# A change to a kernel

A Trainium2 kernel in Tile for eight cores. Each change is traced through the code before it is run; then its result is given, and at the end why.

## The inputs

From the reference program:

~~~python
kernel_name = 'mk_seq_postln_d1_jaxref_r8_3449e5'
~~~

The reference program's inputs, by name, type and shape, before any split over the cores:

~~~text
L0_attn_x: bfloat16 [2, 1024, 256]
L0_attn_Wq: bfloat16 [256, 256]
L0_attn_Wk: bfloat16 [256, 64]
L0_attn_Wv: bfloat16 [256, 64]
L0_attn_Wo: bfloat16 [256, 256]
L0_ffn_router_w: bfloat16 [8, 256]
L0_ffn_gate_up_proj: bfloat16 [8, 256, 1024]
L0_ffn_down_proj: bfloat16 [8, 512, 256]
L0_ffn_shared_gate_w: bfloat16 [256, 512]
L0_ffn_shared_up_w: bfloat16 [256, 512]
L0_ffn_shared_down_w: bfloat16 [512, 256]
~~~

## The kernel

This version passes the check below.

~~~python
from contextlib import ExitStack
import ml_dtypes
import numpy as np
import concourse.bass as bass
import concourse.tile as tile
from concourse import mybir
from concourse.replica_groups import get_cc_xor_peer_info
BF = mybir.dt.bfloat16
F32 = mybir.dt.float32
U32 = mybir.dt.uint32
I32 = mybir.dt.int32
OP = mybir.AluOpType
AF = mybir.ActivationFunctionType
AX = mybir.AxisListType
ET = mybir.EngineType
SLOPES = [2.0 ** (-0.5 * (i + 1)) for i in range(4)]
PAIRS = [
    [(0, 0, 128), (1, 0, 128)],
    [(2, 0, 128), (3, 0, 128)],
    [(1, 1, 128), (0, 1, 96)],
    [(2, 1, 128), (3, 1, 128)],
    [(3, 2, 128), (2, 2, 64)],
]
CAP = 64
QK2 = 6300.0
def input_shard_spec():
    return {"L0_attn_x": ("core_a", None, None)}
def _bf(a):
    return a.astype(ml_dtypes.bfloat16).astype(np.float64)
def _consts():
    c = np.zeros((8, 128, 32), np.float32)
    p = np.arange(128, dtype=np.float64)
    c[:, :, 0] = (np.arange(8) % 4 != 0).astype(np.float32)[:, None]
    c[:, :, 1] = 256.0 * (np.arange(8) % 4)[:, None] + p
    c[:, :, 2] = 1e-5
    c[:, :, 5:7] = -0.5
    c[:, :, 8:16] = 8.0 - np.arange(8)
    for g in range(4):
        c[:, 32 * g + 16 : 32 * g + 18, 3:5] = 1.0
        c[:, 32 * g + 18, 4] = -512.0 * SLOPES[g]
        c[:, 32 * g : 32 * g + 16, 16 + g] = 1.0
    return c
def _ktab():
    k = np.zeros((128, 512), np.float64)
    col = np.arange(512, dtype=np.float64)
    for g in range(4):
        v = 4.0 * SLOPES[g] * (col - 320)
        k[32 * g + 16] = _bf(v)
        k[32 * g + 17] = v - _bf(v)
        k[32 * g + 18] = 1.0
    return k.astype(ml_dtypes.bfloat16)
class _Slots:
    def __init__(self, pool, places):
        self.pool, self.places, self.n = pool, places, 0
    def tile(self, shape, dtype, name, tag):
        at = self.places[self.n % len(self.places)]
        self.n += 1
        return self.pool.tile(shape, dtype, name=f"{name}{tag}{self.n}", offset=at)
def kernel(tc, ins, outs):
    nc = tc.nc
    x = ins["L0_attn_x"]
    out = outs[0]
    V, S, G, T = nc.vector, nc.scalar, nc.gpsimd, nc.tensor
    cdram = nc.inline_tensor(_consts(), name="kconst")
    kdram = nc.inline_tensor(_ktab(), name="kbias")
    with ExitStack() as stack:
        P = stack.enter_context(tc.sbuf_pool(name="sb", bufs=1))
        W = stack.enter_context(tc.sbuf_pool(name="wk", bufs=3))
        PP = stack.enter_context(tc.psum_pool(name="ps", bufs=1))
        PS, PO, PM = _Slots(PP, (0, 4096)), _Slots(PP, (8192, 10240)), _Slots(PP, (12288, 14336))
        stack.enter_context(tc.manual_schedule(engines={ET.PE, ET.Activation, ET.DVE, ET.Pool, ET.SP}))
        wq = P.tile([128, 2, 256], BF, name="wq")
        wk = P.tile([128, 2, 64], BF, name="wk")
        wv = P.tile([128, 2, 64], BF, name="wv")
        wo = P.tile([128, 2, 256], BF, name="wo")
        rw = P.tile([8, 256], BF, name="rw")
        sgw = P.tile([128, 2, 512], BF, name="sgw")
        suw = P.tile([128, 2, 512], BF, name="suw")
        sdw = P.tile([128, 4, 256], BF, name="sdw")
        gu = P.tile([128, 8, 2, 1024], BF, name="gu")
        dn = P.tile([128, 8, 4, 256], BF, name="dn")
        xo = P.tile([128, 2, 256], BF, name="xo")
        xh = P.tile([128, 2, 256], BF, name="xh")
        cst = P.tile([128, 32], F32, name="cst")
        ktab = P.tile([128, 512], BF, name="ktab")
        kn = lambda ap: ap.rearrange("(n p) d -> p n d", p=128)
        nc.scalar.dma_start(out=wk[:], in_=kn(ins["L0_attn_Wk"]))
        nc.scalar.dma_start(out=wq[:], in_=kn(ins["L0_attn_Wq"]))
        nc.scalar.dma_start(out=ktab[:], in_=kdram[:, :])
        S.preload_act_table_set("exp_and_others")
        pid_sp = nc.sync.partition_id()
        r_sp = nc.sync.snap(pid_sp % 4)
        nc.sync.dma_start(out=xo[:], in_=kn(x[0, bass.ds(r_sp * 256, 256), :]))
        nc.sync.dma_start(out=cst[:], in_=cdram[bass.ds(pid_sp, 1)].rearrange("o p f -> (o p) f"))
        nc.sync.dma_start(out=xh[:], in_=kn(x[0, bass.ds(((r_sp + 3) % 4) * 256, 256), :]))
        nc.sync.dma_start(out=wv[:], in_=kn(ins["L0_attn_Wv"]))
        nc.sync.dma_start(out=wo[:], in_=kn(ins["L0_attn_Wo"]))
        nc.sync.dma_start(out=rw[:], in_=ins["L0_ffn_router_w"][:, :])
        nc.sync.dma_start(out=sgw[:], in_=kn(ins["L0_ffn_shared_gate_w"]))
        nc.sync.dma_start(out=suw[:], in_=kn(ins["L0_ffn_shared_up_w"]))
        nc.sync.dma_start(out=sdw[:], in_=kn(ins["L0_ffn_shared_down_w"]))
        for e in range(8):
            nc.sync.dma_start(out=gu[:, e], in_=kn(ins["L0_ffn_gate_up_proj"][e]))
            nc.sync.dma_start(out=dn[:, e], in_=kn(ins["L0_ffn_down_proj"][e]))
        ident = P.tile([128, 128], BF, name="ident")
        tri = P.tile([128, 128], BF, name="tri")
        upx = P.tile([128, 128], BF, name="upx")
        onesb = P.tile([128, 128], BF, name="onesb")
        G.memset(onesb[:], 1.0)
        G.affine_select(out=ident[:], in_=onesb[:], pattern=[[-1, 128]], compare_op=OP.is_equal, fill=0.0, base=0, channel_multiplier=1)
        G.affine_select(out=upx[:], in_=onesb[:], pattern=[[1, 128]], compare_op=OP.is_gt, fill=0.0, base=0, channel_multiplier=-1)
        G.affine_select(out=tri[:], in_=onesb[:], pattern=[[1, 128]], compare_op=OP.is_ge, fill=0.0, base=0, channel_multiplier=-1)
        io512 = P.tile([128, 512], BF, name="io512")
        G.iota(io512[:], pattern=[[1, 512]], base=-256, channel_multiplier=0, allow_small_or_imprecise_dtypes=True)
        eoff = P.tile([128, 8], BF, name="eoff")
        G.iota(eoff[:], pattern=[[CAP, 8]], base=-256, channel_multiplier=0, allow_small_or_imprecise_dtypes=True)
        junk = P.tile([128, 512], BF, name="junk")
        wqp = P.tile([128, 2, 4, 4, 32], BF, name="wqp")
        wkp = P.tile([128, 2, 4, 32], BF, name="wkp")
        wva = P.tile([128, 2, 4, 17], BF, name="wva")
        xT = P.tile([128, 2, 512], BF, name="xT")
        V.memset(junk[:].bitcast(U32), 0)
        V.memset(wkp[:].rearrange("p k g d -> p (k g d)").bitcast(U32), 0)
        V.memset(wqp[:].rearrange("p k j g d -> p (k j g d)").bitcast(U32), 0)
        V.memset(wva[:], 0.0)
        def warm(n, w=512):
            jp = PM.tile([128, 512], F32, name="jp", tag="m")
            for _ in range(n):
                T.matmul(jp[:, 0:w], onesb[:], junk[:, 0:w], start=True, stop=True)
        warm(7)
        V.tensor_copy(wkp[:, :, :, 0:16], wk[:].rearrange("p k (g d) -> p k g d", g=4))
        for k in range(2):
            V.tensor_copy(wqp[:, k, :, :, 0:16], wq[:, k, :].rearrange("p (g j d) -> p j g d", g=4, j=4))
        tps = []
        for xx in (xo, xh):
            tp = PO.tile([128, 2, 256], BF, name="tp", tag="o")
            for h in range(2):
                for n in range(2):
                    T.transpose(tp[:, h, n * 128 : n * 128 + 128], xx[:, n, h * 128 : h * 128 + 128], ident[:])
            tps.append(tp)
        V.tensor_copy(xT[:, :, 256:512], tps[0][:])
        S.copy(xT[:, :, 0:256], tps[1][:])
        kO = P.tile([128, 256], BF, name="kO")
        kH = P.tile([128, 256], BF, name="kH")
        qT = [P.tile([128, 4, 128], BF, name=f"qT{t}") for t in range(2)]
        def k_proj(pool, tag, lo):
            kps = pool.tile([128, 256], F32, name="kps", tag=tag)
            for k in range(2):
                T.matmul(kps[:], wkp[:, k].rearrange("p g d -> p (g d)"), xT[:, k, lo : lo + 256], start=k == 0, stop=k == 1)
            return kps
        def q_proj(pool, tag, t):
            qps = pool.tile([128, 4, 128], F32, name="qps", tag=tag)
            for j in range(4):
                for k in range(2):
                    T.matmul(qps[:, j, :], wqp[:, k, j].rearrange("p g d -> p (g d)"), xT[:, k, 256 + 128 * t : 384 + 128 * t], start=k == 0, stop=k == 1)
            return qps
        kps = k_proj(PM, "m", 256)
        V.tensor_tensor(kO[:], kps[:], ktab[:, 256:512], OP.add)
        qps = q_proj(PM, "m", 0)
        S.activation(qT[0][:], qps[:], AF.Identity, bias=cst[:, 3:4])
        rwT = P.tile([128, 2, 8], BF, name="rwT")
        rwc = P.tile([128, 2, 8], F32, name="rwc")
        rwp = P.tile([128, 2, 2, 8], BF, name="rwp")
        woT = P.tile([128, 2, 256], BF, name="woT")
        wrp = P.tile([128, 2, 2, 8], BF, name="wrp")
        def router_weights():
            rtp = PM.tile([128, 2, 8], BF, name="rtp", tag="m")
            for k in range(2):
                T.transpose(rtp[:, k, :], rw[:, k * 128 : k * 128 + 128], ident[0:8, 0:8])
            V.tensor_copy(rwT[:], rtp[:])
            wtp = PM.tile([128, 2, 256], BF, name="wtp", tag="m")
            for h in range(2):
                for n in range(2):
                    T.transpose(wtp[:, h, n * 128 : n * 128 + 128], wo[:, n, h * 128 : h * 128 + 128], ident[:])
            V.tensor_copy(woT[:], wtp[:])
            yield
            swp = PM.tile([128, 8], F32, name="swp", tag="m")
            for k in range(2):
                T.matmul(swp[:], onesb[:], rwT[:, k, :], start=k == 0, stop=k == 1)
            for k in range(2):
                V.scalar_tensor_tensor(rwc[:, k, :], swp[:], -1.0 / 256.0, rwT[:, k, :], OP.mult, OP.add)
            V.tensor_copy(rwp[:, 0], rwc[:])
            V.tensor_tensor(rwp[:, 1], rwc[:], rwp[:, 0], OP.subtract)
            yield
            wrs = PM.tile([128, 2, 8], F32, name="wrs", tag="m")
            for n in range(2):
                for h in range(2):
                    for w in range(2):
                        T.matmul(wrs[:, n, :], woT[:, h, n * 128 : n * 128 + 128], rwp[:, w, h, :], start=h + w == 0, stop=h + w == 2)
            V.tensor_copy(wrp[:, 0], wrs[:])
            V.tensor_tensor(wrp[:, 1], wrs[:], wrp[:, 0], OP.subtract)
            yield
        rwg = router_weights()
        kps = k_proj(PO, "o", 0)
        V.tensor_tensor(kH[:], kps[:], ktab[:, 0:256], OP.add)
        pts = {}
        first = [True, True]
        o = []
        o_bank = []
        vaH = P.tile([128, 2, 4, 17], BF, name="vaH")
        vaO = P.tile([128, 2, 4, 17], BF, name="vaO")
        G.memset(vaO[:], 1.0)
        G.tensor_copy(vaH[:], cst[:, 0:1, None, None].to_broadcast([128, 2, 4, 17]))
        def s_step(u):
            t, pr = divmod(u, 5)
            s = PS.tile([128, 1024], F32, name="s", tag="s")
            w = 0
            for g, d, nq in PAIRS[pr]:
                kb = 2 + t - d
                kk = (kH, kO)[kb // 2][32 * g : 32 * g + 32, (kb % 2) * 128 : (kb % 2) * 128 + 128]
                T.matmul(s[:, w : w + 4 * nq], kk, qT[t][32 * g : 32 * g + 32, :, 0:nq], start=True, stop=True)
                w += 4 * nq
            pt = W.tile([128, 1024], BF, name="pt", bufs=5)
            S.activation(pt[:, 0:w], s[:, 0:w], AF.Exp, scale=0.25)
            pts[u] = pt
        def mask(u):
            pv = pts[u][:].rearrange("p (n q) -> p n q", n=8)
            V.tensor_tensor(pv, pv, tri[:, None, :].to_broadcast([128, 8, 128]), OP.mult)
        def av_step(u):
            t, pr = divmod(u, 5)
            w = 0
            for g, d, nq in PAIRS[pr]:
                for j in range(4):
                    T.matmul(o[t][0:nq, 4 * g + j, :], pts[u][:, w : w + nq], (vaH, vaO)[(2 + t - d) // 2][:, (t - d) % 2, g, :], start=first[t], stop=pr == 4, skip_group_check=True)
                    first[t] = False
                    w += nq
        s_step(0)
        s_step(1)
        V.tensor_copy(wva[:, :, :, 0:16], wv[:].rearrange("p k (g d) -> p k g d", g=4))
        next(rwg)
        vps = PM.tile([128, 4, 4, 17], F32, name="vps", tag="m")
        for b in (2, 3, 0, 1):
            for k in range(2):
                T.matmul(vps[:, b].rearrange("p g d -> p (g d)"), xT[:, k, 128 * b : 128 * b + 128], wva[:, k].rearrange("p g d -> p (g d)"), start=k == 0, stop=k == 1)
        V.tensor_copy(vaO[:, :, :, 0:16], vps[:, 2:4, :, 0:16])
        s_step(2)
        qps = q_proj(PO, "o", 1)
        o_bank.append(PO.tile([128, 512], F32, name="o0", tag="o"))
        o.append(o_bank[0][:, 0:272].rearrange("p (h d) -> p h d", h=16))
        mask(0)
        V.tensor_scalar(qT[1][:], qps[:], cst[:, 4:5], None, OP.add)
        mask(1)
        V.tensor_scalar(vaH[:, :, :, 0:16], vps[:, 0:2, :, 0:16], cst[:, 0:1], None, OP.mult)
        o_bank.append(PO.tile([128, 512], F32, name="o1", tag="o"))
        o.append(o_bank[1][:, 0:272].rearrange("p (h d) -> p h d", h=16))
        strips = P.tile([128, 4], BF, name="strips")
        sqq = P.tile([128, 2, 512], BF, name="sqq")
        sqk = P.tile([128, 256], BF, name="sqk")
        G.tensor_copy(strips[:], cst[:, 16:20])
        G.tensor_tensor(sqk[:], kO[:], kO[:], OP.mult)
        for t in range(2):
            qf = qT[t][:].rearrange("p j q -> p (j q)")
            G.tensor_tensor(sqq[:, t, :], qf, qf, OP.mult)
        ev = [P.tile([128, 8, 256], BF, name=f"ev{t}") for t in range(2)]
        kall = P.tile([1, 8, 1], F32, name="kall")
        cc = stack.enter_context(
            tc.collective(replica_groups=[list(range(8))], shared_outs=[ev[0][:], ev[1][:], kall[:]], sems=7)
        )
        def logits_x(lg, t):
            for w in range(2):
                for k in range(2):
                    T.matmul(lg, xT[:, k, 256 + 128 * t : 384 + 128 * t], rwp[:, w, k, :], start=w + k == 0, stop=False)
        def logits_o(lg, oT):
            for w in range(2):
                for k in range(2):
                    T.matmul(lg, oT[:, k, :], wrp[:, w, k, :], start=False, stop=w + k == 2)
        st = P.tile([128, 2, V.BN_STATS_DIM], F32, name="st")
        mv = P.tile([128, 2, V.BN_AGGR_DIM], F32, name="mv")
        rs = [P.tile([128, 1], F32, name=f"rs{t}") for t in range(2)]
        nb = P.tile([128, 1], F32, name="nb")
        mx = [P.tile([128, 1], F32, name=f"mx{t}") for t in range(2)]
        mlg = [P.tile([128, 1], F32, name=f"mlg{t}") for t in range(2)]
        sc = [P.tile([128, 1], F32, name=f"sc{t}") for t in range(2)]
        oh = [P.tile([128, 8], BF, name=f"oh{t}") for t in range(2)]
        pos = [P.tile([128, 1], F32, name=f"pos{t}") for t in range(2)]
        pj = [P.tile([128, 8], F32, name=f"pj{t}") for t in range(2)]
        pm = [P.tile([128, 512], BF, name=f"pm{t}") for t in range(2)]
        x1b = [P.tile([128, 256], BF, name=f"x1b{t}") for t in range(2)]
        x1s = [P.tile([128, 256], BF, name=f"x1s{t}") for t in range(2)]
        x1T = [P.tile([128, 2, 128], BF, name=f"x1T{t}") for t in range(2)]
        rec = [P.tile([128, 16], F32, name=f"rec{t}") for t in range(2)]
        on = [P.tile([128, 16, 16], BF, name=f"on{t}") for t in range(2)]
        oT = [P.tile([128, 2, 128], BF, name=f"oT{t}") for t in range(2)]
        lgs, yps = {}, {}
        def rstd(dst, var):
            V.tensor_scalar(var, var, 1e-5, None, OP.add)
            G.tensor_tensor(dst, var, cst[:, 5:6], OP.pow)
        def c_rec(t):
            V.reciprocal(rec[t][:], o[t][:, :, 16])
        def c_on(t):
            V.tensor_tensor(on[t][:], o[t][:, :, 0:16], rec[t][:, :, None].to_broadcast([128, 16, 16]), OP.mult)
        def c_lgx(t):
            lgs[t] = PM.tile([128, 8], F32, name="lg", tag="m")
            logits_x(lgs[t][:], t)
        def c_res(t):
            yps[t] = PO.tile([128, 256], F32, name=f"yps{t}", tag="o")
            T.matmul(yps[t][:], ident[:], xo[:, t, :], start=True, stop=False)
        def c_T(t):
            otp = PM.tile([128, 2, 128], BF, name="otp", tag="m")
            onf = on[t][:].rearrange("p h d -> p (h d)")
            for k in range(2):
                T.transpose(otp[:, k, :], onf[:, k * 128 : k * 128 + 128], ident[:])
            V.tensor_copy(oT[t][:], otp[:])
        def c_mm(t):
            logits_o(lgs[t][:], oT[t])
            for k in range(2):
                T.matmul(yps[t][:], oT[t][:, k, :], wo[:, k, :], start=False, stop=k == 1)
            V.tensor_reduce(mx[t][:], lgs[t][:], AX.X, OP.max)
            V.tensor_tensor(oh[t][:], lgs[t][:], mx[t][:].to_broadcast([128, 8]), OP.is_ge)
            V.bn_stats(st[:, t, :], yps[t][:])
            V.tensor_scalar(mlg[t][:], mx[t][:], 0.5, None, OP.mult)
            if t:
                c_sc(0)
            V.bn_aggr(mv[:, t, :], st[:, t, :])
        def c_rs(t):
            rstd(rs[t][:], mv[:, t, 1:2])
        BANK = (0, 2048, 4096, 6144)
        pres = {}
        def c_pre(t):
            pres[t] = PM.tile([128, 8], F32, name="pre", tag="m") if t else PP.tile([128, 8], F32, name="pre0", offset=BANK[1])
            T.matmul(pres[t][:], onesb[0:1, :], eoff[0:1, :], start=True, stop=False)
            if t:
                T.matmul(pres[t][:], onesb[:], oh[0][:], start=False, stop=False)
            T.matmul(pres[t][:], upx[:], oh[t][:], start=False, stop=True)
        def c_pj(t):
            V.scalar_tensor_tensor(pj[t][:], pres[t][:], 1.0, oh[t][:], OP.mult, OP.mult, accum_out=pos[t][:])
        def c_pm(t):
            V.tensor_scalar(pm[t][:], io512[:], pos[t][:], None, OP.is_equal)
        def c_x1b(t):
            if t:
                V.tensor_scalar(x1b[t][:], yps[t][:], mv[:, t, 0:1], rs[t][:], OP.subtract, OP.mult)
            else:
                V.scalar_tensor_tensor(nb[:], mv[:, t, 0:1], -1.0, rs[t][:], OP.mult, OP.mult)
                S.activation(x1b[t][:], yps[t][:], AF.Identity, bias=nb[:], scale=rs[t][:])
        def c_sc(t):
            V.tensor_scalar(sc[t][:], sc[t][:], 0.5, 0.5, OP.mult, OP.add)
        def c_x1s(t):
            V.tensor_scalar(x1s[t][:], x1b[t][:], sc[t][:], None, OP.mult)
        def c_tanh(t):
            S.activation(sc[t][:], mlg[t][:], AF.Tanh, scale=rs[t][:])
        def c_x1T(t):
            xtp = PM.tile([128, 2, 128], BF, name="xtp", tag="m") if t else xtp0
            for k in range(2):
                T.transpose(xtp[:, k, :], x1b[t][:, k * 128 : k * 128 + 128], ident[:])
            (V.tensor_copy if t else S.copy)(x1T[t][:], xtp[:])
        shg, shu, sg, sa = {}, {}, {}, {}
        def sh_mm(t, name, w, bank, fs=range(4), into=None):
            ps = into or PP.tile([128, 4, 128], F32, name=f"{name}{t}", offset=BANK[bank])
            for f in fs:
                for k in range(2):
                    T.matmul(ps[:, f, :], w[:, k, f * 128 : f * 128 + 128], x1T[t][:, k, :], start=k == 0, stop=k == 1)
            return ps
        def sh_silu(t):
            sg[t] = W.tile([128, 4, 128], BF, name="sg")
            sa[t] = W.tile([128, 4, 128], BF, name="sa")
            S.activation(sg[t][:], shg[t][:], AF.Silu)
        def sh_mul(t):
            V.tensor_tensor(sa[t][:], shu[t][:], sg[t][:], OP.mult)
        ops = {}
        def sh_down(t):
            ops[t] = PO.tile([128, 256], F32, name=f"ops{t}", tag="o")
            T.matmul(ops[t][:], ident[:], x1b[t][:], start=True, stop=False, skip_group_check=True)
            for f in range(4):
                T.matmul(ops[t][:], sa[t][:, f, :], sdw[:, f, :], start=False, stop=False, skip_group_check=True)
        pmT = [P.tile([128, 4, 128], BF, name=f"pmT{t}") for t in range(2)]
        def pm_T(t, eng):
            ptp = PM.tile([128, 4, 128], BF, name="ptp", tag="m")
            for c in range(4):
                T.transpose(ptp[:, c, :], pm[t][:, c * 128 : c * 128 + 128], ident[:])
            eng(pmT[t][:], ptp[:])
        ys = [P.tile([128, 256], BF, name=f"ys{c}") for c in range(4)]
        eas = {}
        xsA = P.tile([128, 2, 128], BF, name="xsA")
        xsB = P.tile([128, 2, 384], BF, name="xsB")
        def gu_step(e, bank):
            gp = PM.tile([128, 2, 4, CAP], F32, name=f"gp{e}", tag="m") if bank is None else PP.tile([128, 2, 4, CAP], F32, name=f"gp{e}", offset=BANK[bank])
            for c in range(8):
                for k in range(2):
                    xk = xsA[:, k, e * CAP : e * CAP + CAP] if e < 2 else xsB[:, k, e * CAP - 128 : e * CAP - 64]
                    T.matmul(gp[:, c // 4, c % 4, :], gu[:, e, k, c * 128 : c * 128 + 128], xk, start=k == 0, stop=k == 1)
            eg = W.tile([128, 4, CAP], BF, name="eg")
            eas[e] = W.tile([128, 4, CAP], BF, name="ea", bufs=8)
            S.activation(eg[:], gp[:, 0], AF.Silu)
            V.tensor_tensor(eas[e][:], gp[:, 1], eg[:], OP.mult)
        def dn_step(pr, copy=S.copy):
            yp = PM.tile([128, 256], F32, name="yp", tag="m")
            for f in range(4):
                for el in range(2):
                    T.matmul(yp[el * 64 : el * 64 + 64, :], eas[2 * pr + el][:, f, :], dn[:, 2 * pr + el, f, :], start=f == 0, stop=f == 3, skip_group_check=True)
            copy(ys[pr][:], yp[:])
        def comb(c, t):
            T.matmul(ops[t][:], pmT[t][:, c, :], ys[c][:], start=False, stop=c == 3, skip_group_check=True)
        def fill_o(n, t=1):
            for _ in range(n):
                T.matmul(o_bank[t][:, 272:512], onesb[:], junk[:, 0:240], start=first[t], stop=False, skip_group_check=True)
        s_step(3)
        av_step(0)
        fill_o(3, 0)
        next(rwg)
        s_step(4)
        fill_o(2, 0)
        av_step(1)
        s_step(5)
        fill_o(1, 0)
        av_step(2)
        s_step(6)
        av_step(3)
        fill_o(1, 0)
        s_step(7)
        mask(5)
        next(rwg)
        av_step(4)
        c_rec(0)
        c_on(0)
        s_step(8)
        fill_o(2)
        c_lgx(0)
        av_step(5)
        fill_o(1)
        s_step(9)
        mask(6)
        S.preload_act_table_set("silu_and_others")
        fill_o(1)
        c_T(0)
        c_res(0)
        fill_o(1)
        c_mm(0)
        c_rs(0)
        av_step(6)
        av_step(7)
        av_step(8)
        fill_o(1)
        av_step(9)
        xtp0 = PP.tile([128, 2, 128], BF, name="xtp0", offset=BANK[0])
        xps = PP.tile([128, 2, 512], F32, name="xps", offset=BANK[2])
        def fill(n):
            for _ in range(n):
                T.matmul(xps[:, 0, :], onesb[:], junk[:], start=True, stop=True)
        c_rec(1)
        c_on(1)
        fill(1)
        c_lgx(1)
        c_pre(0)
        c_T(1)
        c_res(1)
        c_x1b(0)
        c_pj(0)
        c_pm(0)
        c_tanh(0)
        fill(1)
        c_mm(1)
        c_x1T(0)
        c_x1s(0)
        c_rs(1)
        pm_T(0, S.copy)
        c_pre(1)
        c_pj(1)
        c_pm(1)
        shg[0] = sh_mm(0, "shg", sgw, 1)
        sh_silu(0)
        c_tanh(1)
        shu[0] = sh_mm(0, "shu", suw, 0)
        c_x1b(1)
        c_sc(1)
        c_x1s(1)
        for k in range(2):
            T.matmul(xps[:, k, :], x1s[0][:, k * 128 : k * 128 + 128], pm[0][:], start=True, stop=False)
        for k in range(2):
            T.matmul(xps[:, k, :], x1s[1][:, k * 128 : k * 128 + 128], pm[1][:], start=False, stop=True)
        sh_mul(0)
        V.tensor_copy(xsA[:], xps[:, :, 0:128])
        S.copy(xsB[:], xps[:, :, 128:512])
        c_x1T(1)
        gu_step(0, 0)
        sh_down(0)
        gu_step(1, None)
        pm_T(1, S.copy)
        shg[1] = sh_mm(1, "shg", sgw, 1)
        sh_silu(1)
        nps = PP.tile([128, 10, 4], F32, name="nps", offset=BANK[2])
        for t in range(2):
            for j in range(4):
                T.matmul(nps[:, 4 * t + j, :], sqq[:, t, j * 128 : j * 128 + 128], strips[:], start=True, stop=True)
            T.matmul(nps[:, 8 + t, :], sqk[:, 128 * t : 128 * t + 128], strips[:], start=True, stop=True)
        gm = P.tile([128, 2], BF, name="gm")
        V.tensor_reduce(gm[:, 0:1], nps[:, 0:8, :], AX.XY, OP.max)
        V.tensor_reduce(gm[:, 1:2], nps[:, 8:10, :], AX.XY, OP.max)
        shu[1] = sh_mm(1, "shu", suw, 3)
        sh_mul(1)
        gu_step(2, 1)
        gu_step(3, 0)
        sh_down(1)
        gu_step(4, 2)
        gu_step(5, 3)
        gtp = PM.tile([1, 512], F32, name="gtp", tag="m")
        for i in range(2):
            T.matmul(gtp[:, i * 128 : i * 128 + 128], gm[:, i : i + 1], ident[:], start=True, stop=True)
        for t in range(2):
            T.matmul(gtp[:, 256:264], onesb[:, 0:1], oh[t][:], start=t == 0, stop=t == 1)
        chk = P.tile([1, 4], F32, name="chk")
        kmx = P.tile([1, 1], F32, name="kmx")
        V.tensor_reduce(kmx[:], gtp[:, 128:256], AX.X, OP.max)
        V.tensor_reduce(chk[:, 0:1], gtp[:, 0:128], AX.X, OP.max)
        V.tensor_reduce(chk[:, 1:2], gtp[:, 256:264], AX.X, OP.max)
        V.tensor_reduce(chk[:, 2:3], gtp[:, 256:264], AX.X, OP.add)
        cc.remote_dma_broadcast_einops(kall[:], kmx[:], remote_sem=cc.sems[6], repeat="R p f -> S p R f")
        cc.wait_inc(cc.sems[6], 16, acquire=[kall[:]])
        km = P.tile([1, 8], F32, name="km")
        oki = P.tile([1, 1], I32, name="oki")
        G.tensor_scalar(km[:], kall[:, :, 0], chk[:, 0:1], QK2, OP.mult, OP.is_le)
        for n in (4, 2, 1):
            G.tensor_tensor(km[:, 0:n], km[:, 0:n], km[:, n : 2 * n], OP.mult)
        G.tensor_scalar(km[:, 1:2], chk[:, 1:2], float(CAP), km[:, 0:1], OP.is_le, OP.mult)
        G.tensor_scalar(oki[:], chk[:, 2:3], 256.0, km[:, 1:2], OP.is_equal, OP.mult)
        dn_step(0)
        dn_step(1)
        gu_step(6, 1)
        gu_step(7, 0)
        S.preload_act_table_set("natural_log_exp_and_others")
        for c in range(2):
            for t in range(2):
                comb(c, t)
        dn_step(2, V.tensor_copy)
        dn_step(3)
        for c in (2, 3):
            for t in range(2):
                comb(c, t)
        okv = nc.values_load(oki[:], min_val=0, max_val=1)
        def slow():
            xf = P.tile([128, 8, 256], BF, name="xf")
            xTf = P.tile([128, 2, 1024], BF, name="xTf")
            vf = P.tile([128, 8, 64], BF, name="vf")
            nc.sync.dma_start(out=xf[:], in_=kn(x[0]))
            for n in range(8):
                tp = PM.tile([128, 2, 128], BF, name="tpf", tag="m")
                for k in range(2):
                    T.transpose(tp[:, k, :], xf[:, n, k * 128 : k * 128 + 128], ident[:])
                V.tensor_copy(xTf[:, :, n * 128 : n * 128 + 128], tp[:])
            kTf = P.tile([128, 1024], BF, name="kTf")
            for c in range(2):
                kp = PM.tile([128, 512], F32, name="kpf", tag="m")
                for k in range(2):
                    T.matmul(kp[:], wkp[:, k].rearrange("p g d -> p (g d)"), xTf[:, k, 512 * c : 512 * c + 512], start=k == 0, stop=k == 1)
                V.tensor_copy(kTf[:, 512 * c : 512 * c + 512], kp[:])
            for n in range(8):
                vp = PM.tile([128, 64], F32, name="vpf", tag="m")
                for k in range(2):
                    T.matmul(vp[:], xTf[:, k, n * 128 : n * 128 + 128], wv[:, k, :], start=k == 0, stop=k == 1)
                V.tensor_copy(vf[:, n, :], vp[:])
            rel = P.tile([128, 1024], F32, name="rel")
            cm = P.tile([128, 1024], F32, name="cm")
            bias = P.tile([128, 1024], F32, name="bias")
            onf = P.tile([128, 2, 256], BF, name="onf")
            S.preload_act_table_set("natural_log_exp_and_others")
            for t in range(2):
                G.iota(rel[:], pattern=[[1, 1024]], base=-128 * t, channel_multiplier=0, allow_small_or_imprecise_dtypes=True)
                V.tensor_scalar(rel[:], rel[:], cst[:, 1:2], None, OP.subtract)
                V.tensor_scalar(cm[:], rel[:], 0.0, -1e30, OP.is_gt, OP.mult)
                for g in range(4):
                    V.scalar_tensor_tensor(bias[:], rel[:], SLOPES[g], cm[:], OP.mult, OP.add)
                    sp = 32 * g
                    for j in range(4):
                        s = PS.tile([128, 1024], F32, name="sf", tag="s")
                        for c in range(2):
                            T.matmul(s[:, 512 * c : 512 * c + 512], qT[t][sp : sp + 16, j, :], kTf[sp : sp + 16, 512 * c : 512 * c + 512], start=True, stop=True)
                        z = W.tile([128, 1024], F32, name="z")
                        m = W.tile([128, 1], F32, name="m")
                        l = W.tile([128, 1], F32, name="l")
                        pe = W.tile([128, 1024], BF, name="pe")
                        pT = W.tile([128, 8, 128], BF, name="pT")
                        V.scalar_tensor_tensor(z[:], s[:], 0.25, bias[:], OP.mult, OP.add)
                        V.tensor_reduce(m[:], z[:], AX.X, OP.max)
                        V.tensor_scalar(m[:], m[:], -1.0, None, OP.mult)
                        S.activation(pe[:], z[:], AF.Exp, bias=m[:], accum_out=l[:])
                        pp = PM.tile([128, 8, 128], BF, name="pp", tag="m")
                        for n in range(8):
                            T.transpose(pp[:, n, :], pe[:, n * 128 : n * 128 + 128], ident[:])
                        S.copy(pT[:], pp[:])
                        oo = PO.tile([128, 16], F32, name="oo", tag="o")
                        for n in range(8):
                            T.matmul(oo[:], pT[:, n, :], vf[:, n, 16 * g : 16 * g + 16], start=n == 0, stop=n == 7)
                        V.reciprocal(l[:], l[:])
                        V.tensor_scalar(onf[:, t, 64 * g + 16 * j : 64 * g + 16 * j + 16], oo[:], l[:], None, OP.mult)
            yf = [PS.tile([128, 256], F32, name=f"yf{t}", tag="s") for t in range(2)]
            oT = W.tile([128, 2, 128], BF, name="oTf")
            lf = P.tile([128, 2, 8], F32, name="lf")
            for t in range(2):
                otp = PM.tile([128, 2, 128], BF, name="otf", tag="m")
                for k in range(2):
                    T.transpose(otp[:, k, :], onf[:, t, k * 128 : k * 128 + 128], ident[:])
                V.tensor_copy(oT[:], otp[:])
                T.matmul(yf[t][:], ident[:], xo[:, t, :], start=True, stop=False)
                for k in range(2):
                    T.matmul(yf[t][:], oT[:, k, :], wo[:, k, :], start=False, stop=k == 1)
                lp = PM.tile([128, 8], F32, name="lp", tag="m")
                logits_x(lp[:], t)
                logits_o(lp[:], oT)
                V.tensor_copy(lf[:, t, :], lp[:])
            mx = P.tile([128, 2, 1], F32, name="mxf")
            mv = P.tile([128, 2, V.BN_AGGR_DIM], F32, name="mvf")
            st = P.tile([128, 2, V.BN_STATS_DIM], F32, name="stf")
            rs = P.tile([128, 2], F32, name="rsf")
            th = P.tile([128, 2], F32, name="thf")
            mlg = P.tile([128, 2], F32, name="mlgf")
            m8 = P.tile([128, 2, 1], F32, name="m8")
            w8 = P.tile([128, 2, 8], F32, name="w8")
            x1f = P.tile([128, 2, 256], BF, name="x1f")
            x1fT = P.tile([128, 2, 256], BF, name="x1fT")
            V.tensor_reduce(mx[:], lf[:], AX.X, OP.max)
            V.tensor_tensor(w8[:], lf[:], mx[:].to_broadcast([128, 2, 8]), OP.is_ge)
            V.tensor_tensor(w8[:], w8[:], cst[:, None, 8:16].to_broadcast([128, 2, 8]), OP.mult)
            V.tensor_reduce(m8[:], w8[:], AX.X, OP.max)
            V.tensor_tensor(w8[:], w8[:], m8[:].to_broadcast([128, 2, 8]), OP.is_equal)
            for t in range(2):
                V.bn_stats(st[:, t, :], yf[t][:])
                V.bn_aggr(mv[:, t, :], st[:, t, :])
            S.activation(rs[:], mv[:, :, 1], AF.Ln, bias=cst[:, 2:3])
            S.activation(rs[:], rs[:], AF.Exp, scale=-0.5)
            V.tensor_tensor(mlg[:], mx[:, :, 0], rs[:], OP.mult)
            S.activation(th[:], mlg[:], AF.Exp, scale=-1.0)
            V.tensor_scalar(th[:], th[:], 1.0, None, OP.add)
            V.reciprocal(th[:], th[:])
            xp = PM.tile([128, 2, 256], BF, name="xpf", tag="m")
            for t in range(2):
                V.tensor_scalar(x1f[:, t, :], yf[t][:], mv[:, t, 0:1], rs[:, t : t + 1], OP.subtract, OP.mult)
                V.tensor_scalar(w8[:, t, :], w8[:, t, :], th[:, t : t + 1], None, OP.mult)
                for k in range(2):
                    T.transpose(xp[:, k, t * 128 : t * 128 + 128], x1f[:, t, k * 128 : k * 128 + 128], ident[:])
            V.tensor_copy(x1fT[:], xp[:])
            S.preload_act_table_set("silu_and_others")
            ow = [PO.tile([128, 256], F32, name=f"ow{t}", tag="o") for t in range(2)]
            for t in range(2):
                T.matmul(ow[t][:], ident[:], x1f[:, t, :], start=True, stop=False, skip_group_check=True)
            for e in range(-1, 8):
                if e < 0:
                    xe = x1fT
                else:
                    xn = W.tile([128, 2, 256], BF, name="xn")
                    xe = W.tile([128, 2, 256], BF, name="xe")
                    xq = PM.tile([128, 2, 256], BF, name="xq", tag="m")
                    for t in range(2):
                        V.tensor_scalar(xn[:, t, :], x1f[:, t, :], w8[:, t, e : e + 1], None, OP.mult)
                        for k in range(2):
                            T.transpose(xq[:, k, t * 128 : t * 128 + 128], xn[:, t, k * 128 : k * 128 + 128], ident[:])
                    V.tensor_copy(xe[:], xq[:])
                for f in range(4):
                    hp = PS.tile([128, 2, 256], F32, name="hp", tag="s")
                    for u in range(2):
                        for k in range(2):
                            w = (sgw, suw)[u][:, k, f * 128 : f * 128 + 128] if e < 0 else gu[:, e, k, 512 * u + 128 * f : 512 * u + 128 * f + 128]
                            T.matmul(hp[:, u, :], w, xe[:, k, :], start=k == 0, stop=k == 1)
                    hg = W.tile([128, 256], BF, name="hg")
                    ha = W.tile([128, 256], BF, name="ha")
                    S.activation(hg[:], hp[:, 0, :], AF.Silu)
                    V.tensor_tensor(ha[:], hp[:, 1, :], hg[:], OP.mult)
                    for t in range(2):
                        T.matmul(ow[t][:], ha[:, t * 128 : t * 128 + 128], sdw[:, f, :] if e < 0 else dn[:, e, f, :], start=False, stop=e == 7 and f == 3, skip_group_check=True)
            S.preload_act_table_set("natural_log_exp_and_others")
            return ow
        x2 = [P.tile([128, 256], BF, name=f"x2{t}") for t in range(2)]
        ov = out[:].flatten_outer_dims().rearrange("(r n p) d -> n p r d", r=8, p=128)
        st2 = P.tile([128, 2, V.BN_STATS_DIM], F32, name="st2")
        mv2 = P.tile([128, 2, V.BN_AGGR_DIM], F32, name="mv2")
        rs2 = P.tile([128, 2], F32, name="rs2")
        nm2 = P.tile([128, 1], F32, name="nm2")
        def ln2(y):
            for t in range(2):
                V.bn_stats(st2[:, t, :], y[t][:])
                V.bn_aggr(mv2[:, t, :], st2[:, t, :])
            G.tensor_scalar(nm2[:], mv2[:, 1, 0:1], -1.0, None, OP.mult)
            for t in range(2):
                S.activation(rs2[:, t : t + 1], mv2[:, t, 1:2], AF.Ln, bias=cst[:, 2:3])
                S.activation(rs2[:, t : t + 1], rs2[:, t : t + 1], AF.Exp, scale=-0.5)
            V.tensor_scalar(x2[0][:], y[0][:], mv2[:, 0, 0:1], rs2[:, 0:1], OP.subtract, OP.mult)
            S.activation(nm2[:], nm2[:], AF.Identity, scale=rs2[:, 1:2])
            S.activation(x2[1][:], y[1][:], AF.Identity, bias=nm2[:], scale=rs2[:, 1:2])
        ln2(ops)
        with tc.If(okv == 0):
            ln2(slow())
        PIECES = [([1], 0), ([2, 3], 0), ([1], 1), ([4, 5, 6, 7], 0), ([2, 3], 1), ([4, 5, 6, 7], 1)]
        for arm in tc.SwitchCoreId([ET.Pool, ET.SP, ET.Activation], n=128):
            r = arm.logical % 8
            peer = lambda q: get_cc_xor_peer_info(arm.logical - r + q, q, node_id_4=arm.node_id_4)
            if r:
                to = peer(r)
                for t in range(2):
                    n = [i for i, (rr, tt) in enumerate(PIECES) if r in rr and t == tt][0]
                    cc.remote_dma(ev[t][:, r, :], x2[t][:], remote_sem=cc.sems[n], pid=to.peer_pid, routing_id=to.peer_routing_id, dma_engine_mask=to.peer_dma_mask)
            else:
                for t in range(2):
                    nc.scalar.dma_start(out=ov[t][:, 0:1], in_=x2[t][:, None, :])
                for n, (rr, t) in enumerate(PIECES):
                    inc = sum(peer(q).peer_dma_mask.bit_count() for q in rr)
                    sl = slice(rr[0], rr[-1] + 1)
                    cc.wait_inc(cc.sems[n], inc, acquire=[ev[t][:, sl, :]])
                    (nc.scalar if n == 2 else nc.sync).dma_start(out=ov[t][:, sl], in_=ev[t][:, sl, :])
~~~

## The check

Each version is built for the chip and then run in the instruction-level simulator with its race detector on. The run must end, and the outputs must be finite and agree with the reference within bounds. A version can fail by a data race, a semaphore race, a deadlock, NaN or inf, wrong values, a read of memory that it has not written, or a refusal by the build. The simulator fills memory that was never written with NaN and refuses most reads of bytes that still belong to an earlier tile. Tile gives a tile its slot at its first write; tiles of one tag take their slots in the order in which the code first writes them, while other ready work may be reordered; a deadlock over slots is found when the kernel is built. The race detector takes semaphore waits and drains, with what follows from them, as order. Queue order serves between TensorE's matmuls and transposes, except in the row-tile case below; on another engine it does not order a compute instruction's write after an earlier compute instruction's read, whatever the distance. It also counts as data races, when nothing orders them, two engines on one PSUM bank and 32-partition quadrant, reads included; two matmuls from different row tiles of one tiling mode into one bank and quadrant; and two Pool instructions in which different Q7 cores both read or both write the same 16 partitions, the cores being counted from each operand's start partition. A wait on an engine's compute instruction covers its earlier compute instructions. Most reads of SBUF or PSUM bytes last written under another tensor's name are refused, padding included.

## Change 1, to the kernel above

~~~diff
--- before.py
+++ after.py
@@ -112,6 +112,8 @@
         G.affine_select(out=tri[:], in_=onesb[:], pattern=[[1, 128]], compare_op=OP.is_ge, fill=0.0, base=0, channel_multiplier=-1)
         io512 = P.tile([128, 512], BF, name="io512")
         G.iota(io512[:], pattern=[[1, 512]], base=-256, channel_multiplier=0, allow_small_or_imprecise_dtypes=True)
+        mones = P.tile([128, 128], BF, name="mones")
+        G.memset(mones[:], -1.0 / 256.0)
         eoff = P.tile([128, 8], BF, name="eoff")
         G.iota(eoff[:], pattern=[[CAP, 8]], base=-256, channel_multiplier=0, allow_small_or_imprecise_dtypes=True)
         junk = P.tile([128, 512], BF, name="junk")
@@ -176,19 +178,18 @@
             yield
             swp = PM.tile([128, 8], F32, name="swp", tag="m")
             for k in range(2):
-                T.matmul(swp[:], onesb[:], rwT[:, k, :], start=k == 0, stop=k == 1)
-            for k in range(2):
-                V.scalar_tensor_tensor(rwc[:, k, :], swp[:], -1.0 / 256.0, rwT[:, k, :], OP.mult, OP.add)
-            V.tensor_copy(rwp[:, 0], rwc[:])
-            V.tensor_tensor(rwp[:, 1], rwc[:], rwp[:, 0], OP.subtract)
+                T.matmul(swp[:], mones[:], rwT[:, k, :], start=k == 0, stop=k == 1)
+            G.tensor_tensor(rwc[:], rwT[:], swp[:, None, :].to_broadcast([128, 2, 8]), OP.add)
+            G.tensor_copy(rwp[:, 0], rwc[:])
+            G.tensor_tensor(rwp[:, 1], rwc[:], rwp[:, 0], OP.subtract)
             yield
             wrs = PM.tile([128, 2, 8], F32, name="wrs", tag="m")
             for n in range(2):
                 for h in range(2):
                     for w in range(2):
                         T.matmul(wrs[:, n, :], woT[:, h, n * 128 : n * 128 + 128], rwp[:, w, h, :], start=h + w == 0, stop=h + w == 2)
-            V.tensor_copy(wrp[:, 0], wrs[:])
-            V.tensor_tensor(wrp[:, 1], wrs[:], wrp[:, 0], OP.subtract)
+            G.tensor_copy(wrp[:, 0], wrs[:])
+            G.tensor_tensor(wrp[:, 1], wrs[:], wrp[:, 0], OP.subtract)
             yield
         rwg = router_weights()
         kps = k_proj(PO, "o", 0)
@@ -235,6 +236,7 @@
         V.tensor_copy(vaO[:, :, :, 0:16], vps[:, 2:4, :, 0:16])
         s_step(2)
         qps = q_proj(PO, "o", 1)
+        next(rwg)
         o_bank.append(PO.tile([128, 512], F32, name="o0", tag="o"))
         o.append(o_bank[0][:, 0:272].rearrange("p (h d) -> p h d", h=16))
         mask(0)
@@ -248,9 +250,10 @@
         sqk = P.tile([128, 256], BF, name="sqk")
         G.tensor_copy(strips[:], cst[:, 16:20])
         G.tensor_tensor(sqk[:], kO[:], kO[:], OP.mult)
-        for t in range(2):
-            qf = qT[t][:].rearrange("p j q -> p (j q)")
-            G.tensor_tensor(sqq[:, t, :], qf, qf, OP.mult)
+        def squares():
+            for t in range(2):
+                qf = qT[t][:].rearrange("p j q -> p (j q)")
+                G.tensor_tensor(sqq[:, t, :], qf, qf, OP.mult)
         ev = [P.tile([128, 8, 256], BF, name=f"ev{t}") for t in range(2)]
         kall = P.tile([1, 8, 1], F32, name="kall")
         cc = stack.enter_context(
@@ -396,10 +399,11 @@
         s_step(3)
         av_step(0)
         fill_o(3, 0)
-        next(rwg)
         s_step(4)
         fill_o(2, 0)
         av_step(1)
+        next(rwg)
+        squares()
         s_step(5)
         fill_o(1, 0)
         av_step(2)
@@ -408,22 +412,20 @@
         fill_o(1, 0)
         s_step(7)
         mask(5)
-        next(rwg)
         av_step(4)
         c_rec(0)
         c_on(0)
+        fill_o(1)
         s_step(8)
-        fill_o(2)
+        fill_o(4)
         c_lgx(0)
-        av_step(5)
-        fill_o(1)
         s_step(9)
         mask(6)
         S.preload_act_table_set("silu_and_others")
-        fill_o(1)
         c_T(0)
         c_res(0)
         fill_o(1)
+        av_step(5)
         c_mm(0)
         c_rs(0)
         av_step(6)
~~~

### Trace

1. Diff hunks in order.
 - Hunk 1 adds `mones`, an SBUF tile [128,128] BF, and a Pool memset to -1/256.
 - Hunk 2 changes the stationary operand of `swp` from `onesb` to `mones`. It replaces two `V.scalar_tensor_tensor` with one `G.tensor_tensor` over `rwT` and a broadcast of `swp`, and moves the writes of `rwp` and `wrp` from V to G.
 - Hunk 3 inserts `next(rwg)` after `q_proj(PO, "o", 1)`.
 - Hunk 4 wraps the `sqq` products in `squares()`.
 - Hunk 5 removes the `next(rwg)` after `av_step(0)`, and adds `next(rwg)` and `squares()` after `av_step(1)`.
 - Hunk 6 removes the `next(rwg)` after `mask(5)`, changes `fill_o` counts on `o_bank[1]`, and moves `av_step(5)` behind `c_res(0)`.

2. `mones`. It takes 128 × 2 = 256 bytes per partition, small growth. The value -1/256 is a power of two, exact in bf16. `G.memset(mones[:], -1.0 / 256.0)` precedes `T.matmul(swp[:], mones[:], rwT[:, k, :], ...)` in the code and Tile orders the read after it. The write covers all 128 columns, so the name is fully written before use.

3. Arithmetic of the new `swp`. Previously the sum over 256 rows was formed with ones and scaled by -1/256 afterwards. Now each product carries the factor -1/256, a power of two, and accumulates in fp32. `rwc = rwT + swp` gives the same centred weights. The shapes agree: `rwT` [128,2,8], `swp[:, None, :]` broadcast to [128,2,8], `rwc` [128,2,8]. The value holds.

4. Where does `swp` live? `swp = PM.tile([128, 8], F32, name="swp", tag="m")`, and `PM = _Slots(PP, (12288, 14336))` with `PP = ... tc.psum_pool(name="ps", bufs=1)`. So `swp` is a PSUM tile, as the output of `T.matmul` must be. The new line `G.tensor_tensor(rwc[:], rwT[:], swp[:, None, :].to_broadcast([128, 2, 8]), OP.add)` runs on `G = nc.gpsimd` with that tile as its second input. The Trainium skill's page "PSUM — Partial Sum Buffer" states that GpSimd has no PSUM read or write port and that any GpSimd operation with a PSUM operand fails the back end's verifier. Is there a copy to SBUF in between, or an engine-agnostic call that could be rerouted? The matmul writes `swp[:]` and the next line reads it; the engine is named explicitly by `G`. Nothing intervenes.

5. The same question for `wrs`. `wrs = PM.tile([128, 2, 8], F32, name="wrs", tag="m")` is PSUM at the other place. `G.tensor_copy(wrp[:, 0], wrs[:])` and `G.tensor_tensor(wrp[:, 1], wrs[:], wrp[:, 0], OP.subtract)` both read it from Pool. These are two further illegal operands. The two middle lines, on `rwp` and `rwc`, touch only SBUF and are legal: `G.tensor_copy(rwp[:, 0], rwc[:])` casts F32 to BF, and the subtraction reads SBUF twice.

6. Do the existing Pool lines show PSUM inputs too? `G.tensor_tensor(sqk[:], kO[:], kO[:], ...)`, `G.tensor_copy(strips[:], cst[:, 16:20])` and `G.tensor_tensor(dst, var, cst[:, 5:6], OP.pow)`, where `var` is in `mv`, all name SBUF tiles. `G.tensor_scalar(km[:], kall[:, :, 0], chk[:, 0:1], ...)` is SBUF as well. In the code before the change `swp` and `wrs` were read by V only. The change introduces the first PSUM operands on Pool.

7. Generator count. `router_weights` has three yields. Calls now: after `V.tensor_copy(wva...)`, after `q_proj(PO, "o", 1)`, after `av_step(1)`: three, so no StopIteration. The third part writes `wrp`, first read by `logits_o` in `c_mm(0)`, later in the code. `woT`, read by the third part, is written in the first.

8. PM slots by count: jp 1, kps 2, qps 3, rtp 4, wtp 5, vps 6, swp 7, wrs 8. Odd counts go to 12288, even to 14336. `vps` holds 14336; `swp` takes 12288, after `wtp`, which was copied to `woT`. `wrs` takes 14336 after both reads of `vps` (`vaO`, then `vaH` before `av_step(0)`). The moved calls do not overwrite live data.

9. `squares()` reads `qT[0]` and `qT[1]`, both written before it, and fills `sqq` before the `nps` matmuls. One call covers both values of t.

10. `fill_o` on `o_bank[1]` now runs 1, 4 and 1 times before `av_step(5)`, each with `start=first[1]`, still True because `fill_o` does not clear it. Does a start there destroy a partial sum? No `av_step` has written that bank yet; the first matmul of `av_step(5)` also has start True, then sets `first[1] = False`. The later `fill_o` calls use start False on columns 272 to 511, disjoint from 0 to 271. `av_step(5)` needs `pts[5]`, masked by `mask(5)`, and `pt` has `bufs=5`.

11. With `av_step(5)` later, `pts[5]` stays live while `s_step(9)` writes its slot. Slots by u mod 5: u=9 takes slot 4, held by u=4 and last read by `av_step(4)`, issued earlier. `pts[5]` sits in slot 0 and no u=10 exists. In PO, `yps0` takes 8192 after `c_on(0)` read `o[0]`, while `o1` is at 10240.

12. Weighing. The reordering, slots and start flags hold. The certain fault is the Pool read of `swp`, repeated twice for `wrs`. It depends on no schedule and is met when the kernel is built, ahead of any simulation. The forecast is a refusal by the build for a GpSimd operand in PSUM.

Verdict before the run: the build refuses it (chance of passing: 2 in 100).

### Result

The version was refused by the build.

~~~text
ValueError: I-275 (InstTensorTensor): ins[1], tensor 'swpm7_272', is in PSUM, which the Pool engine (nc.gpsimd) cannot read or write, and the compiler refuses it. Issue this instruction on nc.vector or nc.scalar, or give it a tensor in SBUF
~~~

## Why change 1 failed

Another version passed the same check. Against the failing version:

~~~diff
--- before.py
+++ after.py
@@ -164,6 +164,7 @@
         rwc = P.tile([128, 2, 8], F32, name="rwc")
         rwp = P.tile([128, 2, 2, 8], BF, name="rwp")
         woT = P.tile([128, 2, 256], BF, name="woT")
+        wrf = P.tile([128, 2, 8], F32, name="wrf")
         wrp = P.tile([128, 2, 2, 8], BF, name="wrp")
         def router_weights():
             rtp = PM.tile([128, 2, 8], BF, name="rtp", tag="m")
@@ -176,20 +177,21 @@
                     T.transpose(wtp[:, h, n * 128 : n * 128 + 128], wo[:, n, h * 128 : h * 128 + 128], ident[:])
             V.tensor_copy(woT[:], wtp[:])
             yield
-            swp = PM.tile([128, 8], F32, name="swp", tag="m")
+            wrs = PM.tile([128, 3, 8], F32, name="wrs", tag="m")
+            swp = wrs[:, 2, :]
             for k in range(2):
-                T.matmul(swp[:], mones[:], rwT[:, k, :], start=k == 0, stop=k == 1)
-            G.tensor_tensor(rwc[:], rwT[:], swp[:, None, :].to_broadcast([128, 2, 8]), OP.add)
+                T.matmul(swp, mones[:], rwT[:, k, :], start=k == 0, stop=k == 1)
+            V.tensor_tensor(rwc[:], rwT[:], wrs[:, 2:3, :].to_broadcast([128, 2, 8]), OP.add)
             G.tensor_copy(rwp[:, 0], rwc[:])
             G.tensor_tensor(rwp[:, 1], rwc[:], rwp[:, 0], OP.subtract)
             yield
-            wrs = PM.tile([128, 2, 8], F32, name="wrs", tag="m")
             for n in range(2):
                 for h in range(2):
                     for w in range(2):
                         T.matmul(wrs[:, n, :], woT[:, h, n * 128 : n * 128 + 128], rwp[:, w, h, :], start=h + w == 0, stop=h + w == 2)
-            G.tensor_copy(wrp[:, 0], wrs[:])
-            G.tensor_tensor(wrp[:, 1], wrs[:], wrp[:, 0], OP.subtract)
+            V.tensor_copy(wrf[:], wrs[:, 0:2, :])
+            G.tensor_copy(wrp[:, 0], wrf[:])
+            G.tensor_tensor(wrp[:, 1], wrf[:], wrp[:, 0], OP.subtract)
             yield
         rwg = router_weights()
         kps = k_proj(PO, "o", 0)
@@ -234,9 +236,9 @@
             for k in range(2):
                 T.matmul(vps[:, b].rearrange("p g d -> p (g d)"), xT[:, k, 128 * b : 128 * b + 128], wva[:, k].rearrange("p g d -> p (g d)"), start=k == 0, stop=k == 1)
         V.tensor_copy(vaO[:, :, :, 0:16], vps[:, 2:4, :, 0:16])
+        next(rwg)
         s_step(2)
         qps = q_proj(PO, "o", 1)
-        next(rwg)
         o_bank.append(PO.tile([128, 512], F32, name="o0", tag="o"))
         o.append(o_bank[0][:, 0:272].rearrange("p (h d) -> p h d", h=16))
         mask(0)
~~~

The refused line is `G.tensor_tensor(rwc[:], rwT[:], swp[:, None, :].to_broadcast([128, 2, 8]), OP.add)`. `swp` is `PM.tile([128, 8], F32, name="swp", tag="m")`, and `PM` draws on `PP`, opened with `tc.psum_pool`. `G` is `nc.gpsimd`. The message names `ins[1]`, tensor `swpm7_272`: the seventh `PM` tile after jp, kps, qps, rtp, wtp and vps. In the passing kernel the only readers of `swp` and `wrs` were `V` instructions, which may read PSUM, and that protected those lines.

The deciding rule is in both the message and the PSUM page of the Trainium skill: GpSimd has no PSUM port and the compiler refuses such an operand.

The same fault stood twice more, in `G.tensor_copy(wrp[:, 0], wrs[:])` and `G.tensor_tensor(wrp[:, 1], wrs[:], wrp[:, 0], OP.subtract)`. The message stops at the first.

The repair computes `rwc` on `V` again. It adds the SBUF tile `wrf`, fills it with `V.tensor_copy(wrf[:], wrs[:, 0:2, :])`, and lets Pool read `wrf`. Every read of `swp` and `wrs` in PSUM is then on `V`, so the cause is removed. Folding `swp` into `wrs[:, 2, :]` saves a PSUM tile but is not what the refusal turned on.

On a chip. The build refuses this version, so no program exists and nothing reaches a chip.

The trace in hindsight. The forecast was right, and by the real cause. Step 4 decided it: it followed `swp` from `PM` to `tc.psum_pool`, found `G` named explicitly, and saw no copy to SBUF between the matmul and the Pool read. Step 8's count of `swp` as the seventh `PM` tile agrees with `swpm7_272` in the message.

Step 5 named two further PSUM reads, of `wrs`. The message does not reach them, but the passing version has neither, since Pool reads `wrf` there. The reordering cleared in steps 7 to 11 was not run in the failing version, so its refusal settles nothing about slots or start flags.

To carry over. When a change moves instructions from VectorE to GpSimd, trace every input and output tile to its pool: a single operand from a PSUM pool makes the build refuse the kernel, so the instruction must stay on VectorE or ScalarE, or be given a tensor in SBUF, an input being first copied there by VectorE or ScalarE.
